# A change to a kernel

A Trainium2 kernel in raw Bass. Each change is traced through the code before it is run; then its result is given, and at the end why.

## The inputs

From the reference program:

~~~python
kernel_name = 'mk_macaron_d1_jaxref_r8_0c67c9'
_drawn_inputs = setup_inputs
def setup_inputs(seed: int=0):
    np.random.seed(seed)
    _w = jnp.asarray
    def _L0_attn_setup():
        import jax, jax.numpy as jnp
        import numpy as np
        BATCH, L, DM, N, R = (2, 256, 128, 16, 64)
        DT_MIN, DT_MAX = (0.001, 0.1)
        key = jax.random.key(seed)
        ks = jax.random.split(key, 6)
        x = jax.random.normal(ks[0], (BATCH, L, DM), jnp.float32)
        W_in = jax.random.normal(ks[1], (DM, 2 * N), jnp.float32) / np.sqrt(DM)
        b_in = jnp.zeros((2 * N,), jnp.float32)
        W_dt1 = jax.random.normal(ks[2], (DM, R), jnp.float32) / np.sqrt(DM)
        b_dt1 = jnp.zeros((R,), jnp.float32)
        dt_std = R ** (-0.5)
        W_dt2 = jax.random.uniform(ks[3], (R, DM), jnp.float32, minval=-dt_std, maxval=dt_std)
        u = jax.random.uniform(ks[4], (DM,), jnp.float32)
        dt0 = jnp.exp(u * (np.log(DT_MAX) - np.log(DT_MIN)) + np.log(DT_MIN))
        b_dt2 = dt0 + jnp.log(-jnp.expm1(-dt0))
        A_row = -(1.0 + jnp.arange(N, dtype=jnp.float32))
        A = jnp.tile(A_row[None, None, None, :], (1, 1, DM, 1))
        D = jnp.ones((DM,), jnp.float32)
        return {'x': x, 'W_in': W_in, 'b_in': b_in, 'W_dt1': W_dt1, 'b_dt1': b_dt1, 'W_dt2': W_dt2, 'b_dt2': b_dt2, 'A': A, 'D': D}
    _L0_attn_in = _L0_attn_setup()
    def _L0_ffn_setup():
        import jax, jax.numpy as jnp
        import numpy as np
        B, T, D = (1, 128, 128)
        E, S, H = (8, 2, 512)
        key = jax.random.key(seed)
        kx, kg, k1, k2, k3 = jax.random.split(key, 5)
        X = jax.random.normal(kx, (B, T, D), jnp.float32)
        Wg = jax.random.normal(kg, (D, E), jnp.float32) * 0.02
        bg = jnp.zeros((E,), jnp.float32)
        W1 = jax.random.normal(k1, (E, D, H), jnp.float32) * 0.02
        W3 = jax.random.normal(k3, (E, D, H), jnp.float32) * 0.02
        W2 = jax.random.normal(k2, (E, H, D), jnp.float32) * 0.02
        return {'X': X, 'Wg': Wg, 'bg': bg, 'W1': W1, 'W2': W2, 'W3': W3}
    _L0_ffn_in = _L0_ffn_setup()
    _d = {'L0_attn_x': _L0_attn_in['x'], 'L0_attn_W_in': _L0_attn_in['W_in'], 'L0_attn_b_in': _L0_attn_in['b_in'], 'L0_attn_W_dt1': _L0_attn_in['W_dt1'], 'L0_attn_b_dt1': _L0_attn_in['b_dt1'], 'L0_attn_W_dt2': _L0_attn_in['W_dt2'], 'L0_attn_b_dt2': _L0_attn_in['b_dt2'], 'L0_attn_A': _L0_attn_in['A'], 'L0_attn_D': _L0_attn_in['D'], 'L0_ffn_Wg': _L0_ffn_in['Wg'], 'L0_ffn_bg': _L0_ffn_in['bg'], 'L0_ffn_W1': _L0_ffn_in['W1'], 'L0_ffn_W2': _L0_ffn_in['W2'], 'L0_ffn_W3': _L0_ffn_in['W3']}
    _x0 = _d['L0_attn_x']
    _d['L0_attn_x'] = jax.random.normal(jax.random.fold_in(jax.random.key(seed), 1), (4, 1024, 128), dtype=_x0.dtype)
    del _x0
    return _d
def setup_inputs(seed=0):
    import zlib
    import numpy as np
    out = dict(_drawn_inputs(seed))
    spreads = {'L0_attn_b_in': (0.0, 0.8),
     'L0_attn_b_dt1': (0.0, 2.0),
     'L0_attn_D': (1.0, 0.2),
     'L0_ffn_bg': (0.0, 0.8)}
    factors = {'L0_ffn_Wg': 8.0, 'L0_ffn_W1': 8.0, 'L0_ffn_W2': 8.0, 'L0_ffn_W3': 8.0}
    for name, (base, spread) in spreads.items():
        noise = np.random.default_rng([zlib.crc32(name.encode()), seed]).standard_normal(out[name].shape)
        drawn = base * np.exp(spread * noise) if base else spread * noise
        out[name] = jnp.asarray(drawn.astype(out[name].dtype))
    for name, factor in factors.items():
        out[name] = (out[name] * factor).astype(out[name].dtype)
    return out
~~~

## The kernel

This version passes the check below. Parts that the changes do not touch are left out, as marked.

~~~python
import concourse.bass as bass
from concourse import mybir
from contextlib import ExitStack
F32 = mybir.dt.float32
I32 = mybir.dt.int32
ALU = mybir.AluOpType
ACT = mybir.ActivationFunctionType
AX = mybir.AxisListType
P = 128
D = 128
SEQS, L = 4, 1024
T = SEQS * L
NT = T // P
TS = L // P
N = 16
R = 64
E, H = 8, 512
HC = H // P
S = 2
KT = S * T // P + E
BANK = 512
QN = T // BANK
EPS = 1e-5
BIG = 3.0e38
TINY = 1e-30
DT_MIN, DT_MAX = 1e-7, 1e6
def counter(eng, sem, start=0):
    n = [start]
    def link(ins):
        n[0] = n[0] + 1
        ins.then_inc(sem, 1)
        eng.wait_ge(sem, n[0])
    return link, n
def macaron(nc, x, W_in, b_in, W_dt1, b_dt1, W_dt2, b_dt2, A, Dp, Wg, bg, W1, W2, W3, out):
    xn_dram = nc.dram_tensor("xn_dram", (T, D), F32).ap()
    y_dram = nc.dram_tensor("y_dram", (S * T + KT * P, D), F32).ap()
    with ExitStack() as whole:
        def sb(name, shape, dt=F32):
            return whole.enter_context(nc.sbuf_tensor(name, shape, dt))
        X = sb("X", [P, NT, D])
        XN = sb("XN", [P, NT, D])
        XT = sb("XT", [D, T])
# ... lines 43 to 45 left out
        ident = sb("ident", [P, P])
        ones = sb("ones", [P, P])
        before = sb("before", [P, P])
        Wgs = sb("Wgs", [D, E])
        bgB = sb("bgB", [P, E])
        W_ins = sb("W_ins", [D, 2 * N])
        b_inB = sb("b_inB", [P, 2 * N])
        W_dt1s = sb("W_dt1s", [D, R])
        b_dt1c = sb("b_dt1c", [R, 1])
        W_dt2s = sb("W_dt2s", [R, D])
        b_dt2c = sb("b_dt2c", [D, 1])
        As = sb("As", [D, N])
        Dc = sb("Dc", [D, 1])
        Ahalf = sb("Ahalf", [D, N])
        Ainv = sb("Ainv", [D, N])
# ... lines 61 to 66 left out
        W = dict(locals())
        load_and_constants(nc, W)
        for layer in range(2):
            normalise(nc, W, f"n{layer}")
            with ExitStack() as ffn:
                def tb(name, shape, dt=F32):
                    return ffn.enter_context(nc.sbuf_tensor(f"{name}_{layer}", shape, dt))
# ... lines 74 to 80 left out
            if layer == 0:
                normalise(nc, W, "nm")
                with nc.sbuf_tensor("DT", [D, T], F32) as DT:
                    W["DT"] = DT
                    steps(nc, W)
                    scan(nc, W)
def load_and_constants(nc, W):
    with ExitStack() as c:
        loaded = c.enter_context(nc.semaphore("loaded"))
        made = c.enter_context(nc.semaphore("made"))
        dv = c.enter_context(nc.semaphore("dv_c"))
        block = c.enter_context(nc.Block())
        small = [(W["Wgs"], W["Wg"]), (W["bgB"], W["bg"].partition_broadcast(P)),
                 (W["W_ins"], W["W_in"]), (W["b_inB"], W["b_in"].partition_broadcast(P)),
# ... lines 95 to 112 left out
        def _(pool):
# ... lines 114 to 116 left out
            pool.wait_ge(made, 2)
# ... lines 118 to 132 left out
        def _(dve):
            link, _n = counter(dve, dv)
            link(nc.vector.memset(W["notfirst"][:, :, :], 1.0))
            nc.vector.memset(W["notfirst"][:, :, 0:1], 0.0)
            dve.wait_ge(loaded, 16 * (4 + len(small)))
            nc.vector.tensor_scalar(W["Ahalf"][:, :], W["As"][:, :], 0.5, None, ALU.mult)
            nc.vector.reciprocal(W["Ainv"][:, :], W["As"][:, :])
def normalise(nc, W, tag):
    X, XN, XT, ident = W["X"], W["XN"], W["XT"], W["ident"]
    with ExitStack() as c:
        sq = c.enter_context(nc.sbuf_tensor(f"sq_{tag}", [P, NT, D], F32))
        mean = c.enter_context(nc.sbuf_tensor(f"mean_{tag}", [P, NT], F32))
        var = c.enter_context(nc.sbuf_tensor(f"var_{tag}", [P, NT], F32))
        rstd = c.enter_context(nc.sbuf_tensor(f"rstd_{tag}", [P, NT], F32))
        psT = [c.enter_context(nc.psum_tensor(f"psT{j}_{tag}", [P, BANK], F32)) for j in range(4)]
        sem = lambda n: c.enter_context(nc.semaphore(f"{n}_{tag}"))
        dv, centred, squared, var_ready, sd_ready, xn_ready, turned, copied, stored = map(
            sem, "dv centred squared var_ready sd_ready xn_ready turned copied stored".split())
        block = c.enter_context(nc.Block())
        def seq(t, b):
            return t[:, TS * b:TS * (b + 1), :]
        @block.vector
        def _(dve):
            link, _n = counter(dve, dv)
# ... lines 157 to 190 left out
        def _(pe):
            per = BANK // P
            for q in range(QN):
                pe.wait_ge(xn_ready, q // 2 + 1)
                if q >= 4:
                    pe.wait_ge(copied, q - 3)
                for j in range(per):
                    last = nc.tensor.transpose(psT[q % 4][:, j * P:(j + 1) * P], XN[:, q * per + j, :],
                                               ident[:, :])
                last.then_inc(turned, 1)
        @block.sync
        def _(sp):
            if tag == "nm":
                return
            rows = W["xn_dram"].rearrange("(i p) d -> p i d", p=P)
            for b in range(SEQS):
                sp.wait_ge(xn_ready, b + 1)
                sp.dma_start(seq(rows, b), seq(XN, b)).then_inc(stored, 16)
            sp.wait_ge(stored, 16 * SEQS)
def route(nc, W, layer):
    XT, ids, rev = W["XT"], W["ids"], W["rev"]
    CH = 8
    NCH = S * NT // CH
    with ExitStack() as c:
        tb = lambda n, shape, dt=F32: c.enter_context(nc.sbuf_tensor(f"{n}_{layer}", shape, dt))
# ... lines 216 to 238 left out
        psL = c.enter_context(nc.psum_tensor(f"psL_{layer}", [P, BANK], F32))
        psA = c.enter_context(nc.psum_tensor(f"psA_{layer}", [P, BANK], F32))
        psB = c.enter_context(nc.psum_tensor(f"psB_{layer}", [P, BANK], F32))
        psR = c.enter_context(nc.psum_tensor(f"psR_{layer}", [P, BANK], F32))
        sem = lambda n: c.enter_context(nc.semaphore(f"{n}_{layer}"))
        dv, logits, gap, expd, chosen_ready, ranked, hot, used, sorted_ = map(
            sem, "dvr logits gap expd chosen_ready ranked hot used sorted".split())
        block = c.enter_context(nc.Block())
# ... lines 247 to 254 left out
            nc.tensor.matmul(psA[:, 0:E * NT], W["before"][:, :], flat, start=True, stop=True)
# ... lines 256 to 264 left out
        def _(act):
            act.wait_ge(gap, 1)
            nc.scalar.activation(m[1][:, :], m[1][:, :], ACT.Exp).then_inc(expd, 1)
        @block.vector
        def _(dve):
            link, _n = counter(dve, dv)
            v = nc.vector
            def over_e(t):
                return t.unsqueeze(2).to_broadcast([P, NT, E])
# ... lines 274 to 337 left out
def experts(nc, W, layer):
    J = 8
    LAG = 2
    AHEAD = 2
    rowG, rowY, wpos, expertW = W["rowG"], W["rowY"], W["wpos"], W["expertW"]
    with ExitStack() as c:
        tb = lambda n, shape, dt=F32: c.enter_context(nc.sbuf_tensor(f"{n}_{layer}", shape, dt))
        ps = lambda n: c.enter_context(nc.psum_tensor(f"{n}_{layer}", [P, BANK], F32))
        sem = lambda n: c.enter_context(nc.semaphore(f"{n}_{layer}"))
# ... lines 347 to 356 left out
        passed = sem("passed")
        psG = [ps(f"psG{j}") for j in range(2)]
        psU = [ps(f"psU{j}") for j in range(2)]
        psY = [ps(f"psY{j}") for j in range(2)]
# ... lines 361 to 365 left out
        block = c.enter_context(nc.Block())
        def column(t, k):
            return t[:, bass.ds(k, 1)]
# ... lines 369 to 372 left out
        def wait(eng, sem_, k, back):
            if not isinstance(k, int) or k - back >= 0:
                eng.wait_ge(sem_, k - back + 1)
# ... lines 376 to 475 left out
                nc.tensor.transpose(psX[:, 0:P], xw[j % 2][:, :], W["ident"][:, :]).then_inc(x_turned, 1)
# ... lines 477 to 518 left out
def combine(nc, W, layer):
    X, XN = W["X"], W["XN"]
    with ExitStack() as c:
        ya = c.enter_context(nc.sbuf_tensor(f"ya_{layer}", [P, S, NT, D], F32))
        sem = lambda n: c.enter_context(nc.semaphore(f"{n}_{layer}"))
        came = [sem(f"came{b}") for b in range(SEQS)]
        dv, summed, sent = sem("dvc"), sem("summed"), sem("sent")
        block = c.enter_context(nc.Block())
# ... lines 527 to 539 left out
        def _(dve):
            link, _n = counter(dve, dv)
            for b in range(SEQS):
                at = slice(TS * b, TS * (b + 1))
                dve.wait_ge(came[b], 16 * S)
                link(nc.vector.tensor_tensor(ya[:, 0, at, :], ya[:, 0, at, :], ya[:, 1, at, :], ALU.add))
                link(nc.vector.tensor_tensor(ya[:, 0, at, :], ya[:, 0, at, :], XN[:, at, :], ALU.add))
                nc.vector.scalar_tensor_tensor(X[:, at, :], ya[:, 0, at, :], 0.5, X[:, at, :], ALU.mult,
                                               ALU.add).then_inc(summed, 1)
def steps(nc, W):
    XT, DT = W["XT"], W["DT"]
    with ExitStack() as c:
        tb = lambda n, shape: c.enter_context(nc.sbuf_tensor(n, shape, F32))
        ps = lambda n: c.enter_context(nc.psum_tensor(n, [P, BANK], F32))
        sem = lambda n: c.enter_context(nc.semaphore(n))
        rT = tb("rT", [R, T])
        u = tb("u", [D, T])
        lnu = tb("lnu", [D, T])
        den = tb("den", [D, T])
        psr = [ps(f"psr{j}") for j in range(2)]
        psz = [ps(f"psz{j}") for j in range(2)]
        low, low_c, z_done, z_taken, abs_ready, u_ready, ln_ready, dv, av = map(
            sem, "low low_c z_done z_taken abs_ready u_ready ln_ready dvs avs".split())
        block = c.enter_context(nc.Block())
        cut = lambda t, q: t[:, q * BANK:(q + 1) * BANK]
        @block.tensor
        def _(pe):
            for q in range(QN):
                if q >= 2:
                    pe.wait_ge(low_c, q - 1)
                nc.tensor.matmul(psr[q % 2][0:R, :], W["W_dt1s"][:, :], cut(XT, q), start=True,
                                 stop=True).then_inc(low, 1)
                pe.wait_ge(low_c, q + 1)
                if q >= 2:
                    pe.wait_ge(z_taken, q - 1)
                nc.tensor.matmul(psz[q % 2][:, :], W["W_dt2s"][:, :], cut(rT, q), start=True,
                                 stop=True).then_inc(z_done, 1)
        @block.scalar
        def _(act):
            for q in range(QN):
                act.wait_ge(low, q + 1)
                nc.scalar.activation(cut(rT, q), psr[q % 2][0:R, :], ACT.Identity,
                                     bias=W["b_dt1c"][:, :]).then_inc(low_c, 1)
            for q in range(QN):
                act.wait_ge(z_taken, q + 1)
                nc.scalar.activation(cut(u, q), cut(DT, q), ACT.Abs).then_inc(av, 1)
                act.wait_ge(av, q + 1)
                nc.scalar.activation(cut(u, q), cut(u, q), ACT.Exp, scale=-1.0).then_inc(u_ready, 1)
            for q in range(QN):
                act.wait_ge(u_ready, q + 1)
                nc.scalar.activation(cut(lnu, q), cut(u, q), ACT.Ln, bias=1.0).then_inc(ln_ready, 1)
        @block.vector
        def _(dve):
            link, _n = counter(dve, dv)
            v = nc.vector
            for q in range(QN):
                dve.wait_ge(z_done, q + 1)
                v.tensor_scalar(cut(DT, q), psz[q % 2][:, :], W["b_dt2c"][:, :], None, ALU.add).then_inc(z_taken, 1)
            for q in range(QN):
                dve.wait_ge(u_ready, q + 1)
                link(v.tensor_scalar(cut(den, q), cut(u, q), 1.0, -1.0, ALU.add, ALU.add))
                link(v.tensor_scalar(cut(den, q), cut(den, q), TINY, None, ALU.max))
                link(v.reciprocal(cut(den, q), cut(den, q)))
            for q in range(QN):
                dve.wait_ge(ln_ready, q + 1)
                link(v.scalar_tensor_tensor(cut(den, q), cut(lnu, q), TINY, cut(den, q), ALU.max, ALU.mult))
                link(v.tensor_tensor(cut(den, q), cut(den, q), cut(u, q), ALU.mult))
                link(v.scalar_tensor_tensor(cut(DT, q), cut(DT, q), 0.0, cut(den, q), ALU.max, ALU.add))
                link(v.tensor_scalar(cut(DT, q), cut(DT, q), DT_MIN, DT_MAX, ALU.max, ALU.min))
def scan(nc, W):
    XT, DT, X = W["XT"], W["DT"], W["X"]
    M = SEQS * N
    with ExitStack() as c:
        tb = lambda n, shape: c.enter_context(nc.sbuf_tensor(n, shape, F32))
        ps = lambda n, w: c.enter_context(nc.psum_tensor(n, [P, w], F32))
        sem = lambda n: c.enter_context(nc.semaphore(n))
        Wrep = tb("Wrep", [D, 2 * N, P])
        abar = [tb(f"abar{j}", [D, L]) for j in range(2)]
        th = [tb(f"th{j}", [D, L]) for j in range(2)]
        bx = tb("bx", [D, L])
        drive = tb("drive", [D, L])
        h = tb("h", [D, L])
        hc = [tb(f"hc{j}", [D, L]) for j in range(2)]
        yT = tb("yT", [D, L])
        passed = sem("passed")
        psB, psC, psY, psO = ps("psBs", L), ps("psCs", L), ps("psYs", L), ps("psO", L)
        wrep_ready, b_there, b_read, c_there, hc_ready, a_ready, t_ready, dv, h_summed, y_taken, \
            o_turned, o_taken = map(sem, ("wrep_ready b_there b_read c_there hc_ready a_ready t_ready dvm "
                                          "h_summed y_taken o_turned o_taken").split())
        block = c.enter_context(nc.Block())
        @block.tensor
        def _(pe):
            def spread(dst, col, t0):
                for q in range(L // BANK):
                    last = nc.tensor.matmul(dst[:, q * BANK:(q + 1) * BANK], Wrep[:, col, :],
                                            XT[:, bass.ds(t0 + q * BANK, BANK)], start=True, stop=True)
                return last
            def summed(b, n):
                pe.wait_ge(hc_ready, b * N + (n + 1))
                if n == 0 and not isinstance(b, int):
                    pe.wait_ge(y_taken, b)
                for q in range(L // BANK):
                    last = nc.tensor.matmul(psY[:, q * BANK:(q + 1) * BANK], W["ident"][:, :],
                                            hc[n % 2][:, q * BANK:(q + 1) * BANK], start=(n == 0),
                                            stop=(n == N - 1))
                last.then_inc(h_summed, 1)
            def sequence(b):
                first = isinstance(b, int)
                for n in range(N):
                    if not first or n > 0:
                        pe.wait_ge(b_read, b * N + n)
                    spread(psB, n, b * L).then_inc(b_there, 1)
                    if not first or n > 0:
                        pe.wait_ge(hc_ready, b * N + n)
                    spread(psC, N + n, b * L).then_inc(c_there, 1)
                    if n > 0:
                        summed(b, n - 1)
                summed(b, N - 1)
                pe.wait_ge(y_taken, b + 1)
                if not first:
                    pe.wait_ge(o_taken, b)
                for i in range(TS):
                    last = nc.tensor.transpose(psO[:, i * P:(i + 1) * P], yT[:, i * P:(i + 1) * P], W["ident"][:, :])
                last.then_inc(o_turned, 1)
            pe.wait_ge(wrep_ready, 1)
            sequence(0)
            with pe.Fori(1, SEQS) as b:
                sequence(b)
        @block.scalar
        def _(act):
            def sequence(b):
                first = isinstance(b, int)
                for n in range(N):
                    if not first or n >= 2:
                        act.wait_ge(hc_ready, b * N + (n - 1))
                        act.sem_inc(passed, 1)
                    dts = DT[:, bass.ds(b * L, L)]
                    nc.scalar.activation(abar[n % 2][:, :], dts, ACT.Exp, scale=W["As"][:, n:n + 1]).then_inc(a_ready, 1)
                    nc.scalar.activation(th[n % 2][:, :], dts, ACT.Tanh, scale=W["Ahalf"][:, n:n + 1]).then_inc(t_ready, 1)
            sequence(0)
            with act.Fori(1, SEQS) as b:
                sequence(b)
        @block.vector
        def _(dve):
            link, count = counter(dve, dv)
            v = nc.vector
            v.tensor_copy(Wrep[:, :, :], W["W_ins"][:, :].unsqueeze(2).to_broadcast([D, 2 * N, P])).then_inc(wrep_ready, 1)
            def sequence(b):
                first = isinstance(b, int)
                xs = XT[:, bass.ds(b * L, L)]
                for n in range(N):
                    dve.wait_ge(b_there, b * N + (n + 1))
                    v.scalar_tensor_tensor(bx[:, :], psB[:, :], W["b_inB"][:, n:n + 1], xs, ALU.add,
                                           ALU.mult).then_inc(b_read, 1)
                    dve.wait_ge(a_ready, b * N + (n + 1))
                    dve.wait_ge(t_ready, b * N + (n + 1))
                    v.scalar_tensor_tensor(th[n % 2][:, :], abar[n % 2][:, :], 1.0, th[n % 2][:, :], ALU.add,
                                           ALU.mult).then_inc(dv, 1)
                    dve.wait_ge(dv, b * (3 * N) + (3 * n + 1))
                    dve.wait_ge(b_read, b * N + (n + 1))
                    v.scalar_tensor_tensor(drive[:, :], th[n % 2][:, :], W["Ainv"][:, n:n + 1], bx[:, :], ALU.mult,
                                           ALU.mult).then_inc(dv, 1)
                    dve.wait_ge(dv, b * (3 * N) + (3 * n + 2))
                    v.tensor_tensor_scan(h[:, :], abar[n % 2][:, :], drive[:, :], 0.0, ALU.mult, ALU.add).then_inc(dv, 1)
                    dve.wait_ge(dv, b * (3 * N) + (3 * n + 3))
                    dve.wait_ge(c_there, b * N + (n + 1))
                    if not first or n >= 2:
                        dve.wait_ge(h_summed, b * N + (n - 1))
                    v.scalar_tensor_tensor(hc[n % 2][:, :], psC[:, :], W["b_inB"][:, N + n:N + n + 1], h[:, :],
                                           ALU.add, ALU.mult).then_inc(hc_ready, 1)
                dve.wait_ge(h_summed, b * N + N)
                if not first:
                    dve.wait_ge(o_turned, b)
                v.scalar_tensor_tensor(yT[:, :], xs, W["Dc"][:, :], psY[:, :], ALU.mult, ALU.add).then_inc(y_taken, 1)
                dve.wait_ge(o_turned, b + 1)
                at = X[:, bass.ds(b * TS, TS), :]
                v.tensor_tensor(at, at, psO[:, :].rearrange("p (i d) -> p i d", d=D), ALU.add).then_inc(o_taken, 1)
            sequence(0)
            with dve.Fori(1, SEQS) as b:
                sequence(b)
_INS = ['L0_attn_x', 'L0_attn_W_in', 'L0_attn_b_in', 'L0_attn_W_dt1', 'L0_attn_b_dt1', 'L0_attn_W_dt2',
        'L0_attn_b_dt2', 'L0_attn_A', 'L0_attn_D', 'L0_ffn_Wg', 'L0_ffn_bg', 'L0_ffn_W1', 'L0_ffn_W2', 'L0_ffn_W3']
def kernel(**inputs):
# ... lines 723 to 727 left out
    for name in _INS:
        a = np.ascontiguousarray(inputs[name])
        arrays[f"in_{name}"] = a
        args.append(nc.dram_tensor(f"in_{name}", a.shape, mybir.dt.from_np(a.dtype), kind="ExternalInput").ap())
    shape = inputs['L0_attn_x'].shape
    out = nc.dram_tensor("out_x", shape, F32, kind="ExternalOutput").ap()
# ... lines 734 to 737 left out
~~~

## The check

Each version is built for the chip and then run in the instruction-level simulator with its race detector on. The run must end, and the outputs must be finite and agree with the reference within bounds. A version can fail by a data race, a semaphore race, a deadlock, NaN or inf, wrong values, a read of memory that it has not written, or a refusal by the build. The simulator fills memory that was never written with NaN and refuses most reads of bytes that still belong to an earlier tile.

## Change 1, to the kernel above

~~~diff
--- before.py
+++ after.py
@@ -3,6 +3,7 @@
 from contextlib import ExitStack
 F32 = mybir.dt.float32
 I32 = mybir.dt.int32
+BF16 = mybir.dt.bfloat16
 ALU = mybir.AluOpType
 ACT = mybir.ActivationFunctionType
 AX = mybir.AxisListType
@@ -24,13 +25,12 @@
 BIG = 3.0e38
 TINY = 1e-30
 DT_MIN, DT_MAX = 1e-7, 1e6
-def counter(eng, sem, start=0):
-    n = [start]
+def linker(dve, W):
     def link(ins):
-        n[0] = n[0] + 1
-        ins.then_inc(sem, 1)
-        eng.wait_ge(sem, n[0])
-    return link, n
+        W["own_steps"] += 1
+        ins.then_inc(W["own_step"], 1)
+        dve.wait_ge(W["own_step"], W["own_steps"])
+    return link
 def macaron(nc, x, W_in, b_in, W_dt1, b_dt1, W_dt2, b_dt2, A, Dp, Wg, bg, W1, W2, W3, out):
     xn_dram = nc.dram_tensor("xn_dram", (T, D), F32).ap()
     y_dram = nc.dram_tensor("y_dram", (S * T + KT * P, D), F32).ap()
@@ -49,7 +49,7 @@
         Wgs = sb("Wgs", [D, E])
         bgB = sb("bgB", [P, E])
         W_ins = sb("W_ins", [D, 2 * N])
-        b_inB = sb("b_inB", [P, 2 * N])
+        pick = sb("pick", [3 * 2 * N, 2 * N, P], BF16)
         W_dt1s = sb("W_dt1s", [D, R])
         b_dt1c = sb("b_dt1c", [R, 1])
         W_dt2s = sb("W_dt2s", [R, D])
@@ -64,6 +64,8 @@
         iotaK = sb("iotaK", [P, KT])
         padrow = sb("padrow", [P, KT])
         notfirst = sb("notfirst", [P, E, NT])
+        own_step = whole.enter_context(nc.semaphore("own_step"))
+        own_steps = 0
         W = dict(locals())
         load_and_constants(nc, W)
         for layer in range(2):
@@ -80,18 +82,17 @@
                 combine(nc, W, layer)
             if layer == 0:
                 normalise(nc, W, "nm")
-                with nc.sbuf_tensor("DT", [D, T], F32) as DT:
-                    W["DT"] = DT
+                with nc.sbuf_tensor("DT", [D, T], F32) as DT, nc.sbuf_tensor("BC3", [3 * 2 * N, T], BF16) as BC3:
+                    W["DT"], W["BC3"] = DT, BC3
                     steps(nc, W)
                     scan(nc, W)
 def load_and_constants(nc, W):
     with ExitStack() as c:
         loaded = c.enter_context(nc.semaphore("loaded"))
         made = c.enter_context(nc.semaphore("made"))
-        dv = c.enter_context(nc.semaphore("dv_c"))
         block = c.enter_context(nc.Block())
         small = [(W["Wgs"], W["Wg"]), (W["bgB"], W["bg"].partition_broadcast(P)),
-                 (W["W_ins"], W["W_in"]), (W["b_inB"], W["b_in"].partition_broadcast(P)),
+                 (W["W_ins"], W["W_in"]),
                  (W["W_dt1s"], W["W_dt1"]), (W["W_dt2s"], W["W_dt2"]),
                  (W["b_dt1c"], W["b_dt1"].rearrange("(r a) -> r a", a=1)),
                  (W["b_dt2c"], W["b_dt2"].rearrange("(r a) -> r a", a=1)),
@@ -114,7 +115,13 @@
             nc.gpsimd.memset(W["ident"][:, :], 0.0).then_inc(made, 1)
             nc.gpsimd.memset(W["before"][:, :], 1.0).then_inc(made, 1)
             nc.gpsimd.memset(W["ones"][:, :], 1.0)
-            pool.wait_ge(made, 2)
+            nc.gpsimd.memset(W["pick"][:, :, :], 0.0).then_inc(made, 1)
+            for g in range(3):
+                pool.wait_ge(made, 3 + g)
+                rows = W["pick"][g * 2 * N:(g + 1) * 2 * N, :, :]
+                nc.gpsimd.affine_select(out=rows, in_=rows, compare_op=ALU.not_equal, fill=1.0, base=0,
+                                        pattern=[[-1, 2 * N], [0, P]], channel_multiplier=1).then_inc(made, 1)
+            pool.wait_ge(made, 6)
             nc.gpsimd.affine_select(out=W["ident"][:, :], in_=W["ident"][:, :], compare_op=ALU.not_equal,
                                     fill=1.0, base=0, pattern=[[-1, P]], channel_multiplier=1)
             nc.gpsimd.affine_select(out=W["before"][:, :], in_=W["before"][:, :], compare_op=ALU.is_gt,
@@ -131,7 +138,7 @@
                            allow_small_or_imprecise_dtypes=True)
         @block.vector
         def _(dve):
-            link, _n = counter(dve, dv)
+            link = linker(dve, W)
             link(nc.vector.memset(W["notfirst"][:, :, :], 1.0))
             nc.vector.memset(W["notfirst"][:, :, 0:1], 0.0)
             dve.wait_ge(loaded, 16 * (4 + len(small)))
@@ -146,14 +153,14 @@
         rstd = c.enter_context(nc.sbuf_tensor(f"rstd_{tag}", [P, NT], F32))
         psT = [c.enter_context(nc.psum_tensor(f"psT{j}_{tag}", [P, BANK], F32)) for j in range(4)]
         sem = lambda n: c.enter_context(nc.semaphore(f"{n}_{tag}"))
-        dv, centred, squared, var_ready, sd_ready, xn_ready, turned, copied, stored = map(
-            sem, "dv centred squared var_ready sd_ready xn_ready turned copied stored".split())
+        centred, squared, var_ready, sd_ready, xn_ready, turned, copied, stored = map(
+            sem, "centred squared var_ready sd_ready xn_ready turned copied stored".split())
         block = c.enter_context(nc.Block())
         def seq(t, b):
             return t[:, TS * b:TS * (b + 1), :]
         @block.vector
         def _(dve):
-            link, _n = counter(dve, dv)
+            link = linker(dve, W)
             for b in range(SEQS):
                 cols = slice(TS * b, TS * (b + 1))
                 link(nc.vector.reduce_sum(mean[:, cols], seq(X, b), axis=AX.X))
@@ -241,8 +248,8 @@
         psB = c.enter_context(nc.psum_tensor(f"psB_{layer}", [P, BANK], F32))
         psR = c.enter_context(nc.psum_tensor(f"psR_{layer}", [P, BANK], F32))
         sem = lambda n: c.enter_context(nc.semaphore(f"{n}_{layer}"))
-        dv, logits, gap, expd, chosen_ready, ranked, hot, used, sorted_ = map(
-            sem, "dvr logits gap expd chosen_ready ranked hot used sorted".split())
+        logits, gap, expd, chosen_ready, ranked, hot, used, sorted_ = map(
+            sem, "logits gap expd chosen_ready ranked hot used sorted".split())
         block = c.enter_context(nc.Block())
         @block.tensor
         def _(pe):
@@ -267,7 +274,7 @@
             nc.scalar.activation(m[1][:, :], m[1][:, :], ACT.Exp).then_inc(expd, 1)
         @block.vector
         def _(dve):
-            link, _n = counter(dve, dv)
+            link = linker(dve, W)
             v = nc.vector
             def over_e(t):
                 return t.unsqueeze(2).to_broadcast([P, NT, E])
@@ -522,7 +529,7 @@
         ya = c.enter_context(nc.sbuf_tensor(f"ya_{layer}", [P, S, NT, D], F32))
         sem = lambda n: c.enter_context(nc.semaphore(f"{n}_{layer}"))
         came = [sem(f"came{b}") for b in range(SEQS)]
-        dv, summed, sent = sem("dvc"), sem("summed"), sem("sent")
+        summed, sent = sem("summed"), sem("sent")
         block = c.enter_context(nc.Block())
         @block.sync
         def _(sp):
@@ -538,7 +545,7 @@
                 sp.wait_ge(sent, 16 * SEQS)
         @block.vector
         def _(dve):
-            link, _n = counter(dve, dv)
+            link = linker(dve, W)
             for b in range(SEQS):
                 at = slice(TS * b, TS * (b + 1))
                 dve.wait_ge(came[b], 16 * S)
@@ -547,176 +554,273 @@
                 nc.vector.scalar_tensor_tensor(X[:, at, :], ya[:, 0, at, :], 0.5, X[:, at, :], ALU.mult,
                                                ALU.add).then_inc(summed, 1)
 def steps(nc, W):
-    XT, DT = W["XT"], W["DT"]
+    XT, DT, BC3 = W["XT"], W["DT"], W["BC3"]
+    C = 2 * N
     with ExitStack() as c:
         tb = lambda n, shape: c.enter_context(nc.sbuf_tensor(n, shape, F32))
         ps = lambda n: c.enter_context(nc.psum_tensor(n, [P, BANK], F32))
         sem = lambda n: c.enter_context(nc.semaphore(n))
-        rT = tb("rT", [R, T])
-        u = tb("u", [D, T])
+        W_in3 = tb("W_in3", [D, 3, C])
+        b_in3 = tb("b_in3", [3 * C, 1])
+        rT = [tb(f"rT{j}", [R, BANK]) for j in range(2)]
+        bc = [tb(f"bc{j}", [3 * C, BANK]) for j in range(2)]
+        u = W["XN"][:, :, :].rearrange("p i d -> p (i d)")
         lnu = tb("lnu", [D, T])
         den = tb("den", [D, T])
         psr = [ps(f"psr{j}") for j in range(2)]
         psz = [ps(f"psz{j}") for j in range(2)]
-        low, low_c, z_done, z_taken, abs_ready, u_ready, ln_ready, dv, av = map(
-            sem, "low low_c z_done z_taken abs_ready u_ready ln_ready dvs avs".split())
+        psbc = [ps(f"psbc{j}") for j in range(2)]
+        b3_loaded, w3_ready, low, low_c, bc_done, bc_taken, z_done, z_taken, abs_ready, u_ready, ln_ready, \
+            lead_ready, rest_ready, mid_ready, last_ready, bc3_done, logged, times_u = map(
+                sem, ("b3_loaded w3_ready low low_c bc_done bc_taken z_done z_taken abs_ready u_ready ln_ready "
+                      "lead_ready rest_ready mid_ready last_ready bc3_done logged times_u").split())
         block = c.enter_context(nc.Block())
         cut = lambda t, q: t[:, q * BANK:(q + 1) * BANK]
+        @block.sync
+        def _(sp):
+            for g in range(3):
+                sp.dma_start(b_in3[g * C:(g + 1) * C, :],
+                             W["b_in"].rearrange("(c a) -> c a", a=1)).then_inc(b3_loaded, 16)
         @block.tensor
         def _(pe):
-            for q in range(QN):
-                if q >= 2:
-                    pe.wait_ge(low_c, q - 1)
-                nc.tensor.matmul(psr[q % 2][0:R, :], W["W_dt1s"][:, :], cut(XT, q), start=True,
-                                 stop=True).then_inc(low, 1)
-                pe.wait_ge(low_c, q + 1)
-                if q >= 2:
-                    pe.wait_ge(z_taken, q - 1)
-                nc.tensor.matmul(psz[q % 2][:, :], W["W_dt2s"][:, :], cut(rT, q), start=True,
-                                 stop=True).then_inc(z_done, 1)
+            pe.wait_ge(w3_ready, 1)
+            for q in range(QN + 1):
+                if q < QN:
+                    if q >= 2:
+                        pe.wait_ge(low_c, q - 1)
+                    nc.tensor.matmul(psr[q % 2][0:R, :], W["W_dt1s"][:, :], cut(XT, q), start=True,
+                                     stop=True).then_inc(low, 1)
+                    if q >= 2:
+                        pe.wait_ge(bc_taken, q - 1)
+                    nc.tensor.matmul(psbc[q % 2][0:3 * C, :], W_in3[:, :, :].rearrange("d g c -> d (g c)"),
+                                     cut(XT, q), start=True, stop=True).then_inc(bc_done, 1)
+                if q >= 1:
+                    pe.wait_ge(low_c, q)
+                    if q >= 3:
+                        pe.wait_ge(z_taken, q - 2)
+                    nc.tensor.matmul(psz[(q - 1) % 2][:, :], W["W_dt2s"][:, :], rT[(q - 1) % 2][:, :],
+                                     start=True, stop=True).then_inc(z_done, 1)
         @block.scalar
         def _(act):
-            for q in range(QN):
-                act.wait_ge(low, q + 1)
-                nc.scalar.activation(cut(rT, q), psr[q % 2][0:R, :], ACT.Identity,
-                                     bias=W["b_dt1c"][:, :]).then_inc(low_c, 1)
-            for q in range(QN):
-                act.wait_ge(z_taken, q + 1)
-                nc.scalar.activation(cut(u, q), cut(DT, q), ACT.Abs).then_inc(av, 1)
-                act.wait_ge(av, q + 1)
-                nc.scalar.activation(cut(u, q), cut(u, q), ACT.Exp, scale=-1.0).then_inc(u_ready, 1)
+            act.wait_ge(b3_loaded, 48)
+            for q in range(QN + 1):
+                if q < QN:
+                    act.wait_ge(low, q + 1)
+                    if q >= 2:
+                        act.wait_ge(z_done, q - 1)
+                    nc.scalar.activation(rT[q % 2][:, :], psr[q % 2][0:R, :], ACT.Identity,
+                                         bias=W["b_dt1c"][:, :]).then_inc(low_c, 1)
+                    act.wait_ge(bc_done, q + 1)
+                    if q >= 2:
+                        act.wait_ge(bc3_done, q - 1)
+                    nc.scalar.activation(bc[q % 2][:, :], psbc[q % 2][0:3 * C, :], ACT.Identity,
+                                         bias=b_in3[:, :]).then_inc(bc_taken, 1)
+                if q >= 1:
+                    z = q - 1
+                    act.wait_ge(z_done, z + 1)
+                    nc.scalar.activation(cut(u, z), psz[z % 2][:, :], ACT.Abs,
+                                         bias=W["b_dt2c"][:, :]).then_inc(abs_ready, 1)
+                    nc.scalar.activation(cut(DT, z), psz[z % 2][:, :], ACT.Relu,
+                                         bias=W["b_dt2c"][:, :]).then_inc(z_taken, 1)
+                    act.wait_ge(abs_ready, z + 1)
+                    nc.scalar.activation(cut(u, z), cut(u, z), ACT.Exp, scale=-1.0).then_inc(u_ready, 1)
             for q in range(QN):
                 act.wait_ge(u_ready, q + 1)
                 nc.scalar.activation(cut(lnu, q), cut(u, q), ACT.Ln, bias=1.0).then_inc(ln_ready, 1)
+        @block.gpsimd
+        def _(pool):
+            for q in range(QN):
+                b = bc[q % 2]
+                pool.wait_ge(lead_ready, q + 1)
+                nc.gpsimd.tensor_tensor(b[0:2 * C, :], b[0:2 * C, :], cut(BC3, q)[0:2 * C, :],
+                                        ALU.subtract).then_inc(rest_ready, 1)
+                pool.wait_ge(mid_ready, q + 1)
+                nc.gpsimd.tensor_tensor(b[0:C, :], b[0:C, :], cut(BC3, q)[0:C, :],
+                                        ALU.subtract).then_inc(last_ready, 1)
+            for q in range(QN):
+                pool.wait_ge(logged, q + 1)
+                nc.gpsimd.tensor_tensor(cut(den, q), cut(den, q), cut(u, q), ALU.mult).then_inc(times_u, 1)
         @block.vector
         def _(dve):
-            link, _n = counter(dve, dv)
+            link = linker(dve, W)
             v = nc.vector
-            for q in range(QN):
-                dve.wait_ge(z_done, q + 1)
-                v.tensor_scalar(cut(DT, q), psz[q % 2][:, :], W["b_dt2c"][:, :], None, ALU.add).then_inc(z_taken, 1)
-            for q in range(QN):
+            v.tensor_copy(W_in3[:, :, :], W["W_ins"][:, :].unsqueeze(1).to_broadcast([D, 3, C])).then_inc(w3_ready, 1)
+            def inverse(q):
                 dve.wait_ge(u_ready, q + 1)
                 link(v.tensor_scalar(cut(den, q), cut(u, q), 1.0, -1.0, ALU.add, ALU.add))
                 link(v.tensor_scalar(cut(den, q), cut(den, q), TINY, None, ALU.max))
                 link(v.reciprocal(cut(den, q), cut(den, q)))
-            for q in range(QN):
-                dve.wait_ge(ln_ready, q + 1)
-                link(v.scalar_tensor_tensor(cut(den, q), cut(lnu, q), TINY, cut(den, q), ALU.max, ALU.mult))
-                link(v.tensor_tensor(cut(den, q), cut(den, q), cut(u, q), ALU.mult))
-                link(v.scalar_tensor_tensor(cut(DT, q), cut(DT, q), 0.0, cut(den, q), ALU.max, ALU.add))
-                link(v.tensor_scalar(cut(DT, q), cut(DT, q), DT_MIN, DT_MAX, ALU.max, ALU.min))
+            for q in range(QN + 1):
+                if q < QN:
+                    dve.wait_ge(bc_taken, q + 1)
+                    v.tensor_copy(cut(BC3, q)[0:3 * C, :], bc[q % 2][:, :]).then_inc(lead_ready, 1)
+                if q >= 1:
+                    inverse(q - 1)
+                if q < QN:
+                    dve.wait_ge(rest_ready, q + 1)
+                    v.tensor_copy(cut(BC3, q)[0:2 * C, :], bc[q % 2][0:2 * C, :]).then_inc(mid_ready, 1)
+                    dve.wait_ge(last_ready, q + 1)
+                    v.tensor_copy(cut(BC3, q)[0:C, :], bc[q % 2][0:C, :]).then_inc(bc3_done, 1)
+            for q in range(QN + 1):
+                if q < QN:
+                    dve.wait_ge(ln_ready, q + 1)
+                    v.scalar_tensor_tensor(cut(den, q), cut(lnu, q), TINY, cut(den, q), ALU.max,
+                                           ALU.mult).then_inc(logged, 1)
+                if q >= 1:
+                    dve.wait_ge(times_u, q)
+                    link(v.tensor_tensor(cut(DT, q - 1), cut(DT, q - 1), cut(den, q - 1), ALU.add))
+                    link(v.tensor_scalar(cut(DT, q - 1), cut(DT, q - 1), DT_MIN, DT_MAX, ALU.max, ALU.min))
 def scan(nc, W):
-    XT, DT, X = W["XT"], W["DT"], W["X"]
-    M = SEQS * N
+    XT, DT, X, BC3 = W["XT"], W["DT"], W["X"], W["BC3"]
+    UN = T // BANK
+    PT = BANK // P
+    RING = 4
+    PIECES = L // BANK
     with ExitStack() as c:
-        tb = lambda n, shape: c.enter_context(nc.sbuf_tensor(n, shape, F32))
-        ps = lambda n, w: c.enter_context(nc.psum_tensor(n, [P, w], F32))
+        tb = lambda n, shape, dt=F32: c.enter_context(nc.sbuf_tensor(n, shape, dt))
+        ps = lambda n: c.enter_context(nc.psum_tensor(n, [P, BANK], F32))
         sem = lambda n: c.enter_context(nc.semaphore(n))
-        Wrep = tb("Wrep", [D, 2 * N, P])
-        abar = [tb(f"abar{j}", [D, L]) for j in range(2)]
-        th = [tb(f"th{j}", [D, L]) for j in range(2)]
-        bx = tb("bx", [D, L])
-        drive = tb("drive", [D, L])
-        h = tb("h", [D, L])
-        hc = [tb(f"hc{j}", [D, L]) for j in range(2)]
-        yT = tb("yT", [D, L])
-        passed = sem("passed")
-        psB, psC, psY, psO = ps("psBs", L), ps("psCs", L), ps("psYs", L), ps("psO", L)
-        wrep_ready, b_there, b_read, c_there, hc_ready, a_ready, t_ready, dv, h_summed, y_taken, \
-            o_turned, o_taken = map(sem, ("wrep_ready b_there b_read c_there hc_ready a_ready t_ready dvm "
-                                          "h_summed y_taken o_turned o_taken").split())
+        pick = W["pick"]
+        th = [tb(f"th{j}", [D, BANK]) for j in range(RING)]
+        bsb = [tb(f"bsb{j}", [D, BANK]) for j in range(2)]
+        bxs = [tb(f"bxs{j}", [D, BANK]) for j in range(2)]
+        drv = [tb(f"drv{j}", [D, BANK]) for j in range(2)]
+        h = [tb(f"h{j}", [D, BANK]) for j in range(2)]
+        hc = [tb(f"hc{j}", [D, BANK]) for j in range(RING)]
+        yT = tb("yT", [D, BANK])
+        start = tb("start", [D, PIECES, N])
+        abar = [ps(f"abar{j}") for j in range(RING)]
+        psB, psY = ps("psBs"), ps("psYs")
+        psC = [ps(f"psCs{j}") for j in range(2)]
+        start_clear, b_there, b_kept, c_there, c_used, decayed, halved, h_kept, driven, bx_there, expm1_there, \
+            recurred, c_summed, y_taken, y_turned, y_added, passed = map(
+                sem, ("start_clear b_there b_kept c_there c_used decayed halved h_kept driven bx_there "
+                      "expm1_there recurred c_summed y_taken y_turned y_added passed").split())
         block = c.enter_context(nc.Block())
+        def walk(*ops):
+            def piece(u):
+                for n in range(N):
+                    for lead, op in ops:
+                        du, dn = divmod(n + lead, N)
+                        if not isinstance(u, int) or 0 <= u + du < UN:
+                            op(u + du, dn)
+            return piece
+        def run(eng, *ops):
+            piece = walk(*ops)
+            for lead in range(3, 0, -1):
+                for its, op in ops:
+                    if its >= lead:
+                        op(0, its - lead)
+            piece(0)
+            with eng.Fori(1, UN - 1) as u:
+                piece(u)
+            piece(UN - 1)
+            for n in range(4):
+                for lead, op in ops:
+                    if n + lead < 0:
+                        op(UN - 1, N + n + lead)
+        def wait(eng, sem_, u, n, back=0):
+            if not isinstance(u, int) or u * N + n - back >= 0:
+                eng.wait_ge(sem_, u * N + (n - back + 1))
+        def later(u):
+            return not isinstance(u, int) or u > 0
+        def cols(t, u):
+            return t[:, bass.ds(u * BANK, BANK)]
         @block.tensor
         def _(pe):
-            def spread(dst, col, t0):
-                for q in range(L // BANK):
-                    last = nc.tensor.matmul(dst[:, q * BANK:(q + 1) * BANK], Wrep[:, col, :],
-                                            XT[:, bass.ds(t0 + q * BANK, BANK)], start=True, stop=True)
-                return last
-            def summed(b, n):
-                pe.wait_ge(hc_ready, b * N + (n + 1))
-                if n == 0 and not isinstance(b, int):
-                    pe.wait_ge(y_taken, b)
-                for q in range(L // BANK):
-                    last = nc.tensor.matmul(psY[:, q * BANK:(q + 1) * BANK], W["ident"][:, :],
-                                            hc[n % 2][:, q * BANK:(q + 1) * BANK], start=(n == 0),
-                                            stop=(n == N - 1))
-                last.then_inc(h_summed, 1)
-            def sequence(b):
-                first = isinstance(b, int)
-                for n in range(N):
-                    if not first or n > 0:
-                        pe.wait_ge(b_read, b * N + n)
-                    spread(psB, n, b * L).then_inc(b_there, 1)
-                    if not first or n > 0:
-                        pe.wait_ge(hc_ready, b * N + n)
-                    spread(psC, N + n, b * L).then_inc(c_there, 1)
-                    if n > 0:
-                        summed(b, n - 1)
-                summed(b, N - 1)
-                pe.wait_ge(y_taken, b + 1)
-                if not first:
-                    pe.wait_ge(o_taken, b)
-                for i in range(TS):
-                    last = nc.tensor.transpose(psO[:, i * P:(i + 1) * P], yT[:, i * P:(i + 1) * P], W["ident"][:, :])
-                last.then_inc(o_turned, 1)
-            pe.wait_ge(wrep_ready, 1)
-            sequence(0)
-            with pe.Fori(1, SEQS) as b:
-                sequence(b)
+            def spread_b(u, n):
+                wait(pe, b_kept, u, n, 1)
+                nc.tensor.matmul(psB[:, :], pick[:, n, :], cols(BC3, u), start=True, stop=True).then_inc(b_there, 1)
+            def spread_c(u, n):
+                wait(pe, c_used, u, n, 2)
+                nc.tensor.matmul(psC[n % 2][:, :], pick[:, N + n, :], cols(BC3, u), start=True,
+                                 stop=True).then_inc(c_there, 1)
+            def sum_c(u, n):
+                wait(pe, c_used, u, n)
+                if n == 0 and later(u):
+                    pe.wait_ge(y_added, u)
+                nc.tensor.matmul(psY[:, :], W["ident"][:, :], hc[n % RING][:, :], start=(n == 0),
+                                 stop=(n == N - 1)).then_inc(c_summed, 1)
+            def turn_y(u, n):
+                if n == N - 1:
+                    pe.wait_ge(y_taken, u + 1)
+                    for i in range(PT):
+                        last = nc.tensor.transpose(psY[:, i * P:(i + 1) * P], yT[:, i * P:(i + 1) * P],
+                                                   W["ident"][:, :])
+                    last.then_inc(y_turned, 1)
+            run(pe, (3, spread_b), (-3, turn_y), (-2, sum_c), (1, spread_c))
         @block.scalar
         def _(act):
-            def sequence(b):
-                first = isinstance(b, int)
-                for n in range(N):
-                    if not first or n >= 2:
-                        act.wait_ge(hc_ready, b * N + (n - 1))
-                        act.sem_inc(passed, 1)
-                    dts = DT[:, bass.ds(b * L, L)]
-                    nc.scalar.activation(abar[n % 2][:, :], dts, ACT.Exp, scale=W["As"][:, n:n + 1]).then_inc(a_ready, 1)
-                    nc.scalar.activation(th[n % 2][:, :], dts, ACT.Tanh, scale=W["Ahalf"][:, n:n + 1]).then_inc(t_ready, 1)
-            sequence(0)
-            with act.Fori(1, SEQS) as b:
-                sequence(b)
+            def keep_h(u, n):
+                wait(act, recurred, u, n)
+                nc.scalar.activation(start[:, 1, n:n + 1], h[n % 2][:, BANK - 1:BANK], ACT.Copy).then_inc(h_kept, 1)
+            def decay(u, n):
+                wait(act, recurred, u, n, RING)
+                wait(act, driven, u, n, RING)
+                act.sem_inc(passed, 1)
+                nc.scalar.activation(abar[n % RING][:, :], cols(DT, u), ACT.Exp,
+                                     scale=W["As"][:, n:n + 1]).then_inc(decayed, 1)
+                nc.scalar.activation(th[n % RING][:, :], cols(DT, u), ACT.Tanh,
+                                     scale=W["Ahalf"][:, n:n + 1]).then_inc(halved, 1)
+            def keep_b(u, n):
+                wait(act, b_there, u, n)
+                wait(act, bx_there, u, n, 2)
+                nc.scalar.activation(bsb[n % 2][:, :], psB[:, :], ACT.Copy).then_inc(b_kept, 1)
+            run(act, (-1, keep_h), (2, decay), (3, keep_b))
+        @block.gpsimd
+        def _(pool):
+            def drive(u, n):
+                wait(pool, expm1_there, u, n)
+                wait(pool, bx_there, u, n)
+                wait(pool, recurred, u, n, 2)
+                nc.gpsimd.tensor_tensor(drv[n % 2][:, :], th[n % RING][:, :], bxs[n % 2][:, :],
+                                        ALU.mult).then_inc(driven, 1)
+            def bx(u, n):
+                wait(pool, b_kept, u, n)
+                wait(pool, driven, u, n, 2)
+                pool.sem_inc(passed, 1)
+                nc.gpsimd.tensor_tensor(bxs[n % 2][:, :], bsb[n % 2][:, :], cols(XT, u),
+                                        ALU.mult).then_inc(bx_there, 1)
+            run(pool, (1, drive), (2, bx))
         @block.vector
         def _(dve):
-            link, count = counter(dve, dv)
             v = nc.vector
-            v.tensor_copy(Wrep[:, :, :], W["W_ins"][:, :].unsqueeze(2).to_broadcast([D, 2 * N, P])).then_inc(wrep_ready, 1)
-            def sequence(b):
-                first = isinstance(b, int)
-                xs = XT[:, bass.ds(b * L, L)]
-                for n in range(N):
-                    dve.wait_ge(b_there, b * N + (n + 1))
-                    v.scalar_tensor_tensor(bx[:, :], psB[:, :], W["b_inB"][:, n:n + 1], xs, ALU.add,
-                                           ALU.mult).then_inc(b_read, 1)
-                    dve.wait_ge(a_ready, b * N + (n + 1))
-                    dve.wait_ge(t_ready, b * N + (n + 1))
-                    v.scalar_tensor_tensor(th[n % 2][:, :], abar[n % 2][:, :], 1.0, th[n % 2][:, :], ALU.add,
-                                           ALU.mult).then_inc(dv, 1)
-                    dve.wait_ge(dv, b * (3 * N) + (3 * n + 1))
-                    dve.wait_ge(b_read, b * N + (n + 1))
-                    v.scalar_tensor_tensor(drive[:, :], th[n % 2][:, :], W["Ainv"][:, n:n + 1], bx[:, :], ALU.mult,
-                                           ALU.mult).then_inc(dv, 1)
-                    dve.wait_ge(dv, b * (3 * N) + (3 * n + 2))
-                    v.tensor_tensor_scan(h[:, :], abar[n % 2][:, :], drive[:, :], 0.0, ALU.mult, ALU.add).then_inc(dv, 1)
-                    dve.wait_ge(dv, b * (3 * N) + (3 * n + 3))
-                    dve.wait_ge(c_there, b * N + (n + 1))
-                    if not first or n >= 2:
-                        dve.wait_ge(h_summed, b * N + (n - 1))
-                    v.scalar_tensor_tensor(hc[n % 2][:, :], psC[:, :], W["b_inB"][:, N + n:N + n + 1], h[:, :],
-                                           ALU.add, ALU.mult).then_inc(hc_ready, 1)
-                dve.wait_ge(h_summed, b * N + N)
-                if not first:
-                    dve.wait_ge(o_turned, b)
-                v.scalar_tensor_tensor(yT[:, :], xs, W["Dc"][:, :], psY[:, :], ALU.mult, ALU.add).then_inc(y_taken, 1)
-                dve.wait_ge(o_turned, b + 1)
-                at = X[:, bass.ds(b * TS, TS), :]
-                v.tensor_tensor(at, at, psO[:, :].rearrange("p (i d) -> p i d", d=D), ALU.add).then_inc(o_taken, 1)
-            sequence(0)
-            with dve.Fori(1, SEQS) as b:
-                sequence(b)
+            def expm1(u, n):
+                wait(dve, decayed, u, n)
+                wait(dve, halved, u, n)
+                v.scalar_tensor_tensor(th[n % RING][:, :], abar[n % RING][:, :], 1.0, th[n % RING][:, :], ALU.add,
+                                       ALU.mult).then_inc(expm1_there, 1)
+            def recur(u, n):
+                wait(dve, driven, u, n)
+                wait(dve, c_used, u, n, 2)
+                wait(dve, h_kept, u, n, 2)
+                v.tensor_tensor_scan(h[n % 2][:, :], abar[n % RING][:, :], drv[n % 2][:, :],
+                                     starts(u, n), ALU.mult, ALU.add).then_inc(recurred, 1)
+            def starts(u, n):
+                if isinstance(u, int):
+                    return start[:, u % PIECES, n:n + 1]
+                return start[:, bass.ds(u % PIECES, 1), n:n + 1].rearrange("d a n -> d (a n)")
+            def times_c(u, n):
+                wait(dve, recurred, u, n)
+                wait(dve, c_there, u, n)
+                wait(dve, c_summed, u, n, RING)
+                v.scalar_tensor_tensor(hc[n % RING][:, :], h[n % 2][:, :], W["Ainv"][:, n:n + 1], psC[n % 2][:, :],
+                                       ALU.mult, ALU.mult).then_inc(c_used, 1)
+            def take_y(u, n):
+                if n == N - 1:
+                    wait(dve, c_summed, u, n)
+                    if later(u):
+                        dve.wait_ge(y_turned, u)
+                    v.scalar_tensor_tensor(yT[:, :], cols(XT, u), W["Dc"][:, :], psY[:, :], ALU.mult,
+                                           ALU.add).then_inc(y_taken, 1)
+            def add_y(u, n):
+                if n == N - 1:
+                    dve.wait_ge(y_turned, u + 1)
+                    at = X[:, bass.ds(u * PT, PT), :]
+                    v.tensor_tensor(at, at, psY[:, :].rearrange("p (i d) -> p i d", d=D), ALU.add).then_inc(y_added, 1)
+            v.memset(start[:, :, :], 0.0).then_inc(start_clear, 1)
+            dve.wait_ge(start_clear, 1)
+            run(dve, (1, expm1), (0, recur), (-1, times_c), (-2, take_y), (-3, add_y))
 _INS = ['L0_attn_x', 'L0_attn_W_in', 'L0_attn_b_in', 'L0_attn_W_dt1', 'L0_attn_b_dt1', 'L0_attn_W_dt2',
         'L0_attn_b_dt2', 'L0_attn_A', 'L0_attn_D', 'L0_ffn_Wg', 'L0_ffn_bg', 'L0_ffn_W1', 'L0_ffn_W2', 'L0_ffn_W3']
 def kernel(**inputs):
~~~

### Trace

1. Hunks in order.
- `BF16` is added, and `counter` becomes `linker` on one long-lived semaphore `own_step`, its count kept in `W["own_steps"]`.
- `b_inB` goes, and `pick` [96, 32, 128] bf16 arrives.
- `BC3` [96, 4096] bf16 lives beside `DT`.
- The constants block drops one DMA, adds a memset and three `affine_select`s, and raises `made` from 2 to 6.
- normalise, route and combine lose their `dv` semaphores.
- `steps` is rebuilt with `W_in3`, `b_in3`, rings `rT`/`bc`, `u` on top of XN, six PSUM banks and work on Pool.
- `scan` is rebuilt over 8 units of 512 columns and 16 states, software pipelined, using eight banks.

2. `own_step`: does the Python count match the hardware count? `W = dict(locals())` takes `own_steps = 0`, each `link` adds one to both, and only DVE increments or waits. No printed `link` is inside a `Fori`, so traced once means run once. The count carries across blocks because the semaphore belongs to `whole`. Parts of normalise, route and experts are left out, so any other use of `dv` or `counter` there is not visible.

3. Constants. `small` is one shorter, and the wait `16 * (4 + len(small))` shrinks with it. Pool: `ident`, `before` and `pick` memsets give made=3. g=0 waits 3 and gives 4, g=1 waits 4 and gives 5, g=2 waits 5 and gives 6. The final wait is 6. Each select covers 32 partitions starting at 0, 32 or 64 and sets 1 where the local row equals the column. So `pick[k, n, :]` is 1 for k mod 32 == n. The rest of this block's Pool code is left out.

4. Space. `pick` costs 32*128*2 = 8192 bytes a partition, less 128 for `b_inB`. In `steps`: X, XN, XT, DT, lnu, den are 16 KiB each, BC3 8, pick 8, the rings 8, about 120 KiB, plus small ones and the tensors of the left-out lines. Scan is smaller. The experts total cannot be formed. PSUM in scan: abar 4, psB, psY, psC 2, which is 8 of 8 banks; in steps 6.

5. `steps`, PE against ACT. q=0: low=1, bc_done=1. q=1: low=2, bc_done=2, then low_c>=1, psz0 from rT0, z_done=1. q=2 waits low_c>=1 and bc_taken>=1 before reusing psr0 and psbc0. q=3 writes psz0 again after z_taken>=1. Could the earlier Abs on psz0 still be reading? PE also waits low_c>=3 there, and ACT issued that third copy after `act.wait_ge(abs_ready, 1)`, so Abs is complete. At q=8 the same holds: low_c>=8 lies behind abs_ready 6, and z_taken>=6. ACT's rT write at q=2 waits z_done>=1, and bc waits bc3_done>=1.

6. The three-way split. DVE copies bc[0:96] to BC3 (lead in all groups). Pool subtracts on rows 0:64, and DVE copies 0:64. Pool subtracts on rows 0:32, and DVE copies 0:32. Does overwriting rows 0:32 lose the lead? Group 2 keeps lead, group 1 keeps mid, group 0 ends with last. `pick` sums all three into fp32 PSUM, so about 24 bits survive. Every handover has its semaphore (lead, rest, mid, last, bc3_done), and Pool's operands are all SBUF.
For deadlock: DVE q=1 runs `inverse(0)` needing u_ready 1, which ACT gives in its iteration 1; that needs z_done 1 and no bc3_done. ACT iteration 2 needs bc3_done 1, from DVE q=0. No circle forms.

7. DT: Relu writes it on ACT, and DVE reads it later without waiting z_taken. DVE waits ln_ready, whose Ln follows Relu in ACT's queue with Exp's completion wait between. The Trainium skill calls the ScalarE queue strict FIFO, but queue order alone is not a visibility promise. Ln(q) waits u_ready(q+1), for an Exp queued behind that Relu, and in the final phase the eight units' Relus lie several ACT instructions back. This is a small residual doubt, resting on in-order completion rather than a named semaphore.

8. `u` over XN: who still needs XN? "nm" stores nothing to DRAM, its transposes end with its block, and layer 1 rewrites XN in `normalise`. The softplus formula is relu(z+b) + ln(1+u)*u/((u+1)-1), and both ACT reads carry bias `b_dt2c`. Values match.

9. `run` indexing. Prologue for PE: spread_b(0,0), spread_b(0,1), then spread_b(0,2) and spread_c(0,0). piece(0) n=0 does spread_b(0,3), and at n=13 spread_b(1,0). The Fori runs u=1..6; at u=6, n=15 it reaches (7,2). piece(7) starts at (7,3) and drops (8,·). Epilogue: sum_c 14, 15; turn_y 13, 14, 15; times_c 15. Each op sees 128 pairs once. In the loop at u=1, take_y handles unit 0 with `y_turned >= 0`, which is harmless.

10. Deadlock in scan, with t the flat tick. DVE: expm1(t+1) needs ACT tick t-1. recur(t) needs driven(t) from Pool tick t-1, c_used(t-2) and h_kept(t-2) from tick t-1. times_c(t-1) needs c_there from PE tick t-2 and c_summed(t-5). Pool drive(t+1) needs expm1(t+1) of tick t and bx_there of tick t-1. ACT decay(t+2) needs recurred(t-2) and driven(t-2). PE spread_b(t+3) needs b_kept(t+2) of tick t-1.
Boundary ticks 17 and 18: PE sum_c(15), DVE take_y; PE turn_y waits y_taken 1; DVE add_y waits y_turned 1; PE sum_c(16) waits y_added 1. At tick 18 DVE's operations before add_y need c_there(17), issued at PE tick 16. The order is acyclic.

11. Buffer reuse. abar/th: back 4 on recurred and driven; expm1 of that slot lies behind driven. bsb: bx_there back 2. bxs: driven back 2. drv: recurred back 2. h: c_used and h_kept back 2. hc: c_summed back 4. psB: b_kept back 1. psC: c_used back 2. yT: y_turned. Each PSUM bank thus passes between engines only through a wait. No DVE operation takes two PSUM inputs, and Pool touches none. `passed` is incremented by ACT and Pool but nobody waits on it.

12. Carried state. keep_h(u,n) writes start[:,1,n]. recur(u+1,n) waits h_kept to at least (u+1)*16+n-1, for n=0 and u=0 that is 15, and keep_h(0,0) is number 1. Odd units read row 1, even units read zeros from row 0, cleared before via `start_clear`. Units 0,1 form sequence 0, so resets fall correctly. Overwriting start by keep_h(u,n) waits for recurred(u,n).

13. Values. (abar+1)*tanh is expm1; Ainv moved to times_c is legal since h is linear from a zero start. Biases are already in BC3. psY accumulates with start at n=0 and stop at 15, with transposes only after take_y. X slice is u*4 of 4 tiles. The pointer with `u % PIECES` depends on the builder supporting a remainder; no printed rule refuses it.

14. Weighing: no certain fault was found. Residual risks are the Relu-to-DVE order on DT, builder acceptance of the dynamic `start` operand, and unseen lines with 8 KiB more in experts. The riskiest new access is DVE reading `start[:,1,n]`, closed by `wait(dve, h_kept, u, n, 2)`. The forecast is a pass.

Verdict before the run: it passes the check (chance of passing: 77 in 100).

### Result

The version passed the check.

## Why change 1 passed

A near version failed with a data race:

~~~text
RaceCondition: Serialization hazard (Pool instruction with Q7 core 0 reading SBUF partitions 32-47 then Pool instruction with Q7 core 2 reading SBUF partitions 32-47): the earlier instruction is Pool instruction #11 and engine Pool is only synchronized with Pool instructions through #8 when the current instruction issues; two Q7 cores both reading, or both writing, the same 16 SBUF partitions at the same time can corrupt data and hang the Pool engine (seen on trn2 hardware). Make the Pool engine wait for the earlier instruction's completion before it issues the current one.
Earlier instruction:
[cut]
~~~

From that version to this one (the hunks that bear on the fault; 12 others are left out):

~~~diff
--- before.py
+++ after.py
@@ -117,9 +117,10 @@
             nc.gpsimd.memset(W["ones"][:, :], 1.0)
             nc.gpsimd.memset(W["pick"][:, :, :], 0.0).then_inc(made, 1)
-            pool.wait_ge(made, 3)
             for g in range(3):
+                pool.wait_ge(made, 3 + g)
                 rows = W["pick"][g * 2 * N:(g + 1) * 2 * N, :, :]
                 nc.gpsimd.affine_select(out=rows, in_=rows, compare_op=ALU.not_equal, fill=1.0, base=0,
-                                        pattern=[[-1, 2 * N], [0, P]], channel_multiplier=1)
+                                        pattern=[[-1, 2 * N], [0, P]], channel_multiplier=1).then_inc(made, 1)
+            pool.wait_ge(made, 6)
             nc.gpsimd.affine_select(out=W["ident"][:, :], in_=W["ident"][:, :], compare_op=ALU.not_equal,
                                     fill=1.0, base=0, pattern=[[-1, P]], channel_multiplier=1)
~~~

The easiest place to break is Pool's constants code. The select on `pick` rows 32:64 starts at partition 32, so Q7 core 0 reads 32-47. The select on `ident` covers all 128 partitions from 0, so core 2 reads 32-47. The two touch different tensors, so no data dependency orders them.

The deciding rule comes from the message: two Q7 cores must not both read, or both write, the same 16 partitions at once. The Trainium skill adds that consecutive Pool instructions are no barrier between cores.

The near version waited `made` 3 once, left its three selects without increments and issued the `ident` select straight after. Its message fits the g=1 select followed by a select from partition 0, likely the one on `ident`; ids #11 and #8 are not mapped to printed lines.

Here each select carries `.then_inc(made, 1)`, and `pool.wait_ge(made, 6)` stands before the `ident` select. Six increments exist (three memsets, three selects), so the value 6 means all are complete. The three row groups 0:32, 32:64 and 64:96 are disjoint; the waits `3 + g` already cover the selects on 0:32 and 32:64, and the final wait adds the one on 64:96 before the `ident` select; whether it would suffice without the waits `3 + g` is not run. On a chip, not run.

The trace in hindsight. The forecast was right. Step 3 recounted `made` correctly (3, 4, 5, 6) and quoted the final wait, but never asked which Q7 core serves partitions 32-47, so the risk was closed by count and not by cause. Step 14 named `start[:,1,n]` as riskiest, while the near version broke at `pick`. The pass settles, for the simulator, step 7's doubt about DT, step 13's operand `u % PIECES`, and the unseen uses of `dv` and the space in experts; steps 2, 3 and 14 rested partly on left-out lines.

To carry over. When Pool instructions are added on a partition range that starts above 0, list which Q7 core serves each 16 partitions in them and in the neighbouring Pool instructions, even on different tensors, and find the completion wait between any two that differ.
